# A change to a kernel

A Trainium2 kernel in raw Bass. Each change is traced through the code before it is run; then its result is given, and at the end why.

## The inputs

From the reference program:

~~~python
kernel_name = 'mk_recurrent_d1_jaxref_r4_e008f3'
_drawn_inputs = setup_inputs
def setup_inputs(seed: int=0):
    np.random.seed(seed)
    _w = jnp.asarray
    def _L0_attn_setup():
        import jax, jax.numpy as jnp
        import numpy as np
        D_MODEL = 256
        N_STATE = 256
        def _ssm_scan(A, B_x):
            a = jnp.broadcast_to(A, B_x.shape)
            def combine(c1, c2):
                a1, b1 = c1
                a2, b2 = c2
                return (a1 * a2, a2 * b1 + b2)
            _, h = jax.lax.associative_scan(combine, (a, B_x), axis=1)
            return h
        key = jax.random.key(seed)
        k_x, k_A, k_Bw, k_Bb, k_Cw, k_Cb = jax.random.split(key, 6)
        x = jax.random.normal(k_x, (8, 512, D_MODEL), dtype=jnp.float32)
        log_A = jax.random.normal(k_A, (N_STATE,), dtype=jnp.float32) * 0.1 - 1.0
        bnd_B = 1.0 / np.sqrt(D_MODEL)
        B_w = jax.random.uniform(k_Bw, (N_STATE, D_MODEL), minval=-bnd_B, maxval=bnd_B, dtype=jnp.float32)
        B_b = jax.random.uniform(k_Bb, (N_STATE,), minval=-bnd_B, maxval=bnd_B, dtype=jnp.float32)
        bnd_C = 1.0 / np.sqrt(N_STATE)
        C_w = jax.random.uniform(k_Cw, (D_MODEL, N_STATE), minval=-bnd_C, maxval=bnd_C, dtype=jnp.float32)
        C_b = jax.random.uniform(k_Cb, (D_MODEL,), minval=-bnd_C, maxval=bnd_C, dtype=jnp.float32)
        return {'x': x, 'log_A': log_A, 'B_w': B_w, 'B_b': B_b, 'C_w': C_w, 'C_b': C_b}
    _L0_attn_in = _L0_attn_setup()
    def _L0_ffn_setup():
        import jax, jax.numpy as jnp
        import numpy as np
        B, S, H, I, E, TOP_K = (1, 512, 256, 512, 8, 2)
        key = jax.random.key(seed)
        ks = jax.random.split(key, 6)
        x = jax.random.normal(ks[0], (B, S, H), dtype=jnp.float32)
        Wr = jax.random.normal(ks[1], (H, E), dtype=jnp.float32) * (1.0 / np.sqrt(H))
        br = jnp.zeros((E,), dtype=jnp.float32)
        W1 = jax.random.normal(ks[2], (E, H, I), dtype=jnp.float32) * (1.0 / np.sqrt(H))
        W3 = jax.random.normal(ks[3], (E, H, I), dtype=jnp.float32) * (1.0 / np.sqrt(H))
        W2 = jax.random.normal(ks[4], (E, I, H), dtype=jnp.float32) * (1.0 / np.sqrt(I))
        return {'x': x, 'Wr': Wr, 'br': br, 'W1': W1, 'W3': W3, 'W2': W2}
    _L0_ffn_in = _L0_ffn_setup()
    _d = {'L0_attn_x': _L0_attn_in['x'], 'L0_attn_log_A': _L0_attn_in['log_A'], 'L0_attn_B_w': _L0_attn_in['B_w'], 'L0_attn_B_b': _L0_attn_in['B_b'], 'L0_attn_C_w': _L0_attn_in['C_w'], 'L0_attn_C_b': _L0_attn_in['C_b'], 'L0_ffn_Wr': _L0_ffn_in['Wr'], 'L0_ffn_br': _L0_ffn_in['br'], 'L0_ffn_W1': _L0_ffn_in['W1'], 'L0_ffn_W3': _L0_ffn_in['W3'], 'L0_ffn_W2': _L0_ffn_in['W2']}
    _x0 = _d['L0_attn_x']
    _d['L0_attn_x'] = jax.random.normal(jax.random.fold_in(jax.random.key(seed), 1), (8, 1024, 256), dtype=_x0.dtype)
    del _x0
    return _d
def setup_inputs(seed=0):
    import zlib
    import numpy as np
    out = dict(_drawn_inputs(seed))
    spreads = {'L0_ffn_br': (0.0, 0.293)}
    factors = {'L0_attn_log_A': 64.0, 'L0_attn_B_b': 8.0, 'L0_attn_C_b': 6.491}
    for name, (base, spread) in spreads.items():
        noise = np.random.default_rng([zlib.crc32(name.encode()), seed]).standard_normal(out[name].shape)
        drawn = base * np.exp(spread * noise) if base else spread * noise
        out[name] = jnp.asarray(drawn.astype(out[name].dtype))
    for name, factor in factors.items():
        out[name] = (out[name] * factor).astype(out[name].dtype)
    return out
~~~

## The kernel

This version passes the check below. Parts that the changes do not touch are left out, as marked.

~~~python
from contextlib import ExitStack, contextmanager
import concourse.bass as bass
from concourse import mybir
P = 128
BATCH, SEQ, D = 8, 1024, 256
E, I = 8, 512
N_STATE = 256
EPS = 1e-5
T = BATCH * SEQ
TILES = T // P
CT = 4
CHUNKS = TILES // CT
CW = CT * P
KD = D // P
ROW = D + 2
KI = I // P
KN = N_STATE // P
TW = 2 * P
PAIR_TILES = 2 * T // TW
# ... lines 20 to 26 left out
W_COLS = 2 * KD * I + KI * D
W3_AT, W2_AT = KD * I, 2 * KD * I
W_PARTS = ((0, KD * I), (W3_AT, KD * I), (W2_AT, KI * D))
LO_AT = W2_AT
# ... lines 31 to 53 left out
def loop(eng, start, end, step):
    with eng.Fori(0, (end - start) // step) as n:
        yield n * step + start
def build(nc, x, log_A, B_w, B_b, C_w, C_b, Wr, br, W1, W3, W2, out):
    f32, f32r, bf16, i32 = mybir.dt.float32, mybir.dt.float32r, mybir.dt.bfloat16, mybir.dt.int32
    ALU, ACT, AX = mybir.AluOpType, mybir.ActivationFunctionType, mybir.AxisListType
    x_v = x.rearrange("b (j p) d -> p (b j) d", p=P)
    out_v = out.rearrange("b (j p) d -> p (b j) d", p=P)
    xn_rows = nc.dram_tensor("xn_rows", [T + TW, ROW], f32).ap()
    xn_v = xn_rows[0:T, 0:D].rearrange("(j p) d -> p j d", p=P)
    weights_v = xn_rows[0:T, D:ROW].rearrange("(j p) k -> p j k", p=P)
    y_rows = nc.dram_tensor("y_rows", [T + TW, D], f32).ap()
    y_v = y_rows[0:T, :].rearrange("(j p) d -> p j d", p=P)
    ctx = ExitStack()
    with ctx:
        def sb(name, shape, dt, where=ctx):
            return where.enter_context(nc.sbuf_tensor(name, shape, dt))
        def sem(name):
            return ctx.enter_context(nc.semaphore(name))
        x_kept = sb("x_kept", [P, LOADED_AGAIN[0] * CT, D], f32)
        h_sb = sb("h_sb", [P, BATCH * KN * SEQ], f32)
        ident = sb("ident", [P, P], f32)
        token_idx = sb("token_idx", [P, SLOT_TILES], i32)
        choice_of = sb("choice_of", [P, SLOT_TILES], f32)
        plan = sb("plan", [P, PLAN], i32)
        token_at = sb("token_at", [P, SLOT_TILES], i32)
        weights = sb("weights", [P, TILES, 2], f32)
        A_sb = sb("A_sb", [P, KN], f32)
        Bb_sb = sb("Bb_sb", [P, KN], f32)
        late_x = ExitStack()
        x_late = sb("x_late", [P, len(LOADED_AGAIN) * CT, D], f32, late_x)
        with ExitStack() as head:
            xnT = sb("xnT", [P, CHUNKS, KD, CW], f32, head)
            scratch = sb("scratch", [P, 2 * CT * D], f32, head)
            BwT = sb("BwT", [P, KD, N_STATE], f32, head)
            Wr_sb = sb("Wr_sb", [P, KD, E], f32, head)
            Wr_q = sb("Wr_q", [P, KD, Q], f32, head)
            stats = sb("stats", [P, 4, CT, 6], f32, head)
            meanvar = sb("meanvar", [P, CHUNKS, CT, 2], f32, head)
            rstd = sb("rstd", [P, CHUNKS, CT], f32, head)
            shift = sb("shift", [P, CHUNKS, CT], f32, head)
            br_sb = sb("br_sb", [P, E], f32, head)
            eps_sb = sb("eps_sb", [P, 1], f32, head)
            zero_bf = sb("zero_bf", [P, 2 * SLOT_TILES], bf16, head)
        with ExitStack() as mid:
# ... lines 99 to 113 stand in the diff
            Cb_raw = sb("Cb_raw", [P, D], f32, tail)
            Cw_raw = sb("Cw_raw", [P, KD, N_STATE], f32, tail)
            CwT = sb("CwT", [P, KN * D], f32, tail)
            pad_to_weights = sb("pad_to_weights", [P, W_COLS - 2 * KN * D - 3 * D - P], f32, tail)
            yy = sb("yy", [P, CHUNKS, CT * D], f32, tail)
        late_x.close()
        with ExitStack() as odd:
            odd_raw = sb("odd_raw", [P, W_COLS], f32, odd)
            odd_W = sb("odd_W", [P, 2 * W_COLS], f32r, odd)
            odd_xh = sb("odd_xh", [P, KD * P], f32r, odd)
            odd_xl = sb("odd_xl", [P, KD * P], f32r, odd)
            odd_h = sb("odd_h", [P, I], f32, odd)
            odd_hh = sb("odd_hh", [P, I], f32r, odd)
            odd_hl = sb("odd_hl", [P, I], f32r, odd)
            odd_y = sb("odd_y", [P, D], f32, odd)
            odd_y_low = sb("odd_y_low", [P, D], f32, odd)
            odd_xg = sb("odd_xg", [P, ROW], f32, odd)
        with ExitStack() as planning:
            odd_weights = sb("odd_weights", [P, 3 * W_COLS], f32, planning)
            plan_work = sb("plan_work", [P, 2 * KD * P + 3 * I], f32, planning)
        del pad_to_weights, odd_weights
        def x_of(c):
# ... lines 136 to 142 stand in the diff
            plan_cursor[0] += cols
            assert plan_cursor[0] <= plan_work.shape[1]
            return plan_work[:, at:at + cols]
        def xn_of(c):
            home = c - SECOND_USE + FIRST_USE if c >= SECOND_USE else c
            return h_sb[:, home * CT * D:(home + 1) * CT * D].rearrange("p (t d) -> p t d", t=CT)
        def wait_home(eng, c):
            if c == SECOND_USE:
                eng.wait_ge(xn_stored[FIRST_USE // 2], 32)
                eng.wait_ge(xnT_psum, FIRST_USE + CHUNKS - SECOND_USE)
        def wait_xn(eng, c):
            eng.wait_ge(xn_dve_ready, DVE_DONE[c])
            eng.wait_ge(xn_pool_ready, POOL_DONE[c])
            eng.wait_ge(xn_act_ready, ACT_DONE[c])
        zeros = xnT[:, 2, 0, 0:ROW]
        tab = [scratch[:, n * 512:(n + 1) * 512] for n in range(4)]
        cursor = [(BATCH - 1) * KN * SEQ]
        def late(cols, dt=f32):
            at = cursor[0]
            cursor[0] += cols
            assert cursor[0] <= BATCH * KN * SEQ
            v = h_sb[:, at:at + cols]
            return v if dt == f32 else v.bitcast(dt)
        Bw_raw = xnT[:, CHUNKS - 1, 0, :].rearrange("p (k d) -> p k d", k=KN)
        root, newton = xnT[:, CHUNKS - 1, 1, 0:TILES], xnT[:, CHUNKS - 1, 1, TILES:3 * TILES]
        before = late(P)
        ones = late(P)
        before_bf, ones_bf = late(P // 2, bf16), late(P // 2, bf16)
        iota_two = late(SLOT_TILES, bf16)
        iota_f = late(SLOT_TILES)
        token_val, edge_step = late(1), late(1)
        rank_desc = late(E)
        ENDS = PAIRS + 4
        slot_ends = tab[3][:, 2 * SLOT_TILES:2 * SLOT_TILES + ENDS]
        slot_ends_lo, slot_ends_hi = late(ENDS // 2, bf16), late(ENDS // 2, bf16)
        slot, edge = slot_ends[:, 0:PAIRS], slot_ends[:, PAIRS:ENDS]
        slot_lo, edge_lo = slot_ends_lo[:, 0:PAIRS], slot_ends_lo[:, PAIRS:ENDS]
        slot_hi, edge_hi = slot_ends_hi[:, 0:PAIRS], slot_ends_hi[:, PAIRS:ENDS]
        m1, m2 = late(TILES), late(TILES)
        key = tab[3][:, 512 - TILES:512]
        chosen = tab[3][:, 0:TILES * E // 2].bitcast(bf16)
        ends, starts, base = late(E), late(E), late(E)
        total_i = late(E, i32)
        logitsT = late(2 * CW)
        def one_hot_places(flat, tiles, cols):
            return flat[:, 0:tiles * 2 * cols].rearrange("p (n c k) -> p n c k", n=tiles, k=2)
# ... lines 189 to 209 left out
        bank = [ctx.enter_context(nc.psum_tensor(f"bank{n}", [P, 512], f32)) for n in range(8)]
# ... lines 211 to 213 left out
        ps_gate, ps_up, ps_xT, ps_y = (bank[0], bank[1]), (bank[2], bank[3]), bank[4], (bank[5], bank[7])
# ... lines 215 to 224 left out
        xn_dve_ready, xn_pool_ready, xn_act_ready = sem("xn_dve_ready"), sem("xn_pool_ready"), sem("xn_act_ready")
# ... lines 226 to 234 left out
        onehot_ready, onehot_used, table_psum, tables_ready = sem("onehot_ready"), sem("onehot_used"), sem("table_psum"), sem("tables_ready")
# ... lines 236 to 243 left out
        ident_r_ready = sem("ident_r_ready")
# ... lines 245 to 248 left out
        xT_psum, xh_ready, xl_ready = sem("xT_psum"), sem("xh_ready"), sem("xl_ready")
        gate_psum, up_psum, silu_ready, h_ready = sem("gate_psum"), sem("up_psum"), sem("silu_ready"), sem("h_ready")
        hh_ready, hl_ready = sem("hh_ready"), sem("hl_ready")
# ... lines 252 to 266 left out
        def w_part(n, low, of=W_sb):
            at, cols = W_PARTS[n]
            if n == 2:
                return of[:, 2 * at:2 * (at + cols)].rearrange("p (k s d) -> p k s d", k=KI, s=2)[:, :, low, :]
            return of[:, low * LO_AT + at:low * LO_AT + at + cols]
        def raw_part(n, of=raw):
            at, cols = W_PARTS[n]
            return of[:, at:at + cols].rearrange("p (k d) -> p k d", k=KI) if n == 2 else of[:, at:at + cols]
        W_v = (W1.rearrange("e (k p) i -> p e k i", p=P), W3.rearrange("e (k p) i -> p e k i", p=P),
               W2.rearrange("e (k p) d -> p e k d", p=P))
        def load_w(eng, n, e, to=raw):
            at, cols = W_PARTS[n]
            k = W_v[n].shape[2]
            source = W_v[n][:, e, :, :] if isinstance(e, int) else W_v[n][:, bass.ds(e, 1), :, :].rearrange("p e k i -> p (e k) i")
            return eng.dma_start(to[:, at:at + cols].rearrange("p (k i) -> p k i", k=k), source)
# ... lines 282 to 285 left out
        def _(eng):
# ... lines 287 to 297 left out
            def zero_rows():
# ... lines 299 to 302 left out
                for rows in (xn_rows, y_rows):
                    cols = rows.shape[1]
                    eng.dma_start(rows[T:T + TW, :].rearrange("(t p) d -> p t d", p=P),
                                  zeros[:, 0:cols].unsqueeze(1).broadcast_to([P, 2, cols])).then_inc(rows_zeroed, 16)
# ... lines 307 to 323 left out
            for n, (at, cols, b) in enumerate(LAST_PARTS):
                t, j = slice(at // D, (at + cols) // D), (CHUNKS - 1) * CT + at // D
                eng.wait_ge(out_ready, 2 * CHUNKS - 1 + n)
                eng.dma_start(out_v[:, j:j + cols // D, :], x_of(CHUNKS - 1)[:, t, :]).then_inc(out_stored, 16)
            eng.wait_ge(out_stored, 16 * (CHUNKS - 1 + len(LAST_PARTS)))
        @block.gpsimd
        def _(eng):
# ... lines 331 to 357 left out
            for c in range(CHUNKS):
                wait_apart(eng, rstd_ready, LN_GROUP[c] + 1)
                wait_home(eng, c)
                for t in POOL_TILES[c]:
                    last = eng.tensor_scalar(xn_of(c)[:, t, :], x_of(c)[:, t, :], meanvar[:, c, t, 0:1], rstd[:, c, t:t + 1],
                                             ALU.subtract, ALU.mult)
# ... lines 364 to 372 left out
            eng.tensor_tensor(w2, w2, w1, ALU.subtract).then_inc(weights_ready, 1)
            eng.wait_ge(pairs_ready, 1)
            def count(out, numbers, limits):
                n = numbers.shape[1]
                each = compared[:, 0:n * E].rearrange("p (n e) -> p n e", e=E)
                link(eng.tensor_tensor(each, numbers.unsqueeze(2).broadcast_to([P, n, E]),
                                       limits.unsqueeze(1).broadcast_to([P, n, E]), ALU.subtract))
# ... lines 380 to 395 left out
            def switches_of(a, b):
                now, just_now = switches[:, a + 1:b + 1], switches[:, a:b]
                switched = plan_f[:, SWITCH_AT + a:SWITCH_AT + b]
                link(eng.tensor_tensor(switched, now, just_now, ALU.subtract))
# ... lines 400 to 404 left out
            link(eng.tensor_tensor(pair_starts, pair_ends, pairs, ALU.subtract))
# ... lines 406 to 431 left out
            eng.tensor_tensor(token_step, token_step, trash, ALU.subtract).then_inc(token_step_ready, 1)
# ... lines 433 to 446 left out
            def odd_experts():
                link(eng.tensor_tensor(odds_before, odd_ends, odd_of, ALU.subtract))
# ... lines 449 to 456 left out
                link(eng.tensor_tensor(same, place.unsqueeze(2).broadcast_to([P, E, E]), place_of.unsqueeze(1).broadcast_to([P, E, E]), ALU.subtract))
# ... lines 458 to 489 left out
            def add_rows(rows, y):
                return eng.indirect_dma_start(out=y_rows, out_offset=rows, in_=y, in_offset=None, bounds_check=T + TW - 1, oob_is_err=True,
# ... lines 492 to 534 left out
        def _(eng):
# ... lines 536 to 540 left out
            def keep_xnT(c):
                eng.wait_ge(xnT_psum, c + 1)
                for k in range(KD):
                    last = eng.activation(xnT[:, c, k, :], bank[c % 2 * 2 + k][:, :], ACT.Copy)
                last.then_inc(xnT_ready, 1)
            def keep_logits(g):
# ... lines 547 to 549 left out
                eng.activation(logitsT[:, g % 2 * CW:(g % 2 + 1) * CW], ps_logitsT[:, :], ACT.Copy).then_inc(logitsT_ready, 1)
# ... lines 551 to 569 left out
            eng.activation(BwT[:, :, :], bank[5][:, :].rearrange("p (k n) -> p k n", k=KD), ACT.Copy).then_inc(BwT_ready, 1)
            eng.wait_ge(small_loaded, 64)
            eng.activation(Wr_q[:, :, 0:E], Wr_sb[:, :, :], ACT.Copy).then_inc(Wr_ready, 1)
# ... lines 573 to 597 left out
            keep_logits(CHUNKS // 4 - 1)
            for m in range(KN):
                keep_bx(BX_EARLY - 1, m)
            for pos in range(BX_EARLY, BX_BEFORE):
                if pos == BX_EARLY + 1:
                    eng.wait_ge(top2_ready, 2)
                    eng.activation(weights[:, :, 1], m2, ACT.Exp).then_inc(ratio_ready, 1)
                if pos == BX_EARLY + 2:
                    eng.activation(A_sb[:, :], A_sb[:, :], ACT.Sigmoid).then_inc(A_ready, 1)
                    eng.activation(shift[:, 0, 0:1], eps_sb[:, :], ACT.Silu)
                    eng.wait_ge(weights_ready, 1)
                    eng.dma_start(weights_v, weights[:, :, :], allow_slow_non_contiguous=True).then_inc(w_stored, 16)
                for m in range(KN):
                    keep_bx(pos, m)
            for pos in range(BX_BEFORE, BX_AFTER):
                for m in range(KN):
                    keep_bx(pos, m)
            def high(n):
                eng.activation(w_part(n, 0), raw_part(n), ACT.Copy).then_inc(w_high[n], 1)
            def switch_at(i):
                if isinstance(i, int) and i == XG_RING:
                    eng.wait_ge(plan_ready, 6)
                return planned(eng, SWITCH_AT + i, E - 1)
            def load_next(n, switch):
                e = planned(eng, PAIR_EXPERT_AT + switch, E - 1)
                wait_apart(eng, w_low[n], switch)
                load_w(eng, n, e).then_inc(raw_loaded[n], 16)
            def high_if(switch, n):
                with eng.If(switch > 0):
                    eng.wait_ge(raw_loaded[n], switch * 16 + 16)
                    high(n)
                    for m in ((), (0, 1), (2,))[n]:
                        load_next(m, switch + 1)
            eng.wait_ge(xn_dve_ready, DVE_DONE[CHUNKS - 1])
            eng.wait_ge(xn_pool_ready, POOL_DONE[CHUNKS - 1])
            eng.activation(ident_r[:, :], ident[:, :], ACT.Copy).then_inc(ident_r_ready, 1)
            eng.wait_ge(table_psum, 1)
            for n in range(3):
                eng.wait_ge(raw_loaded[n], 16)
                high(n)
            eng.wait_ge(tables_ready, 1)
            eng.wait_ge(choice_ready, 1)
            eng.wait_ge(plan_ready, 4)
            for pos in range(BX_AFTER, CHUNKS - 1):
                for m in range(KN):
                    keep_bx(pos, m)
# ... lines 644 to 650 stand in the diff
                eng.wait_ge(gate_psum, 2 * i + (n + 1))
# ... lines 652 to 658 stand in the diff
                    eng.activation(y_low[:, t, :], ps_y[t][:, D:2 * D], ACT.Identity, scale=w_slot[:, bass.ds(2 * i + t, 1)]).then_inc(y_low_ready, 1)
            def keep_C():
                eng.wait_ge(c_loaded, 48)
                eng.wait_ge(rows_cleared, 1)
                eng.activation(Cb_rows[CB_ROWS[1]:CB_ROWS[1] + 1, 0:D], Cb_raw[CB_ROWS[1]:CB_ROWS[1] + 1, :], ACT.Copy).then_inc(Cb_hi_ready, 1)
                for n in range(2):
                    eng.activation(Cb_rows[0:1, n * D:(n + 1) * D], Cb_raw[0:1, :], ACT.Copy).then_inc(Cb_ready, 1)
                eng.wait_ge(CwT_psum, 1)
                eng.activation(CwT[:, :], bank[6][:, :], ACT.Copy).then_inc(CwT_ready, 1)
            def odd_load(j):
                wait_apart(eng, odd_plan_ready, 1)
                if not isinstance(j, int) or j:
                    wait_apart(eng, odd_w_low, 3 * j)
                e = planned(eng, ODD_EXPERT_AT + j, E - 1)
                for n in range(3):
                    load_w(eng, n, e, odd_raw).then_inc(odd_raw_loaded, 16)
            def odd_high(j, n):
                eng.wait_ge(odd_raw_loaded, 48 * j + 48)
                eng.activation(w_part(n, 0, odd_W), raw_part(n, odd_raw), ACT.Copy).then_inc(odd_w_high, 1)
            def odd_piece(n, j):
                if n == 4:
                    eng.wait_ge(odd_xT_psum, j + 1)
                    eng.activation(odd_xh[:, :], ps_odd[:, 0:KD * P], ACT.Copy).then_inc(odd_xh_ready, 1)
                elif n in (5, 6):
                    eng.wait_ge(odd_up_psum, 2 * j + (n - 4))
                    eng.activation(odd_h[:, (n - 5) * D:(n - 4) * D], ps_odd[:, 0:D], ACT.Silu).then_inc(odd_silu_ready, 1)
                elif n == 7:
                    eng.wait_ge(odd_hT_psum, j + 1)
                    eng.activation(odd_hh[:, :], ps_odd[:, :], ACT.Copy).then_inc(odd_hh_ready, 1)
            def odd_keep_y_low(j):
                eng.wait_ge(odd_weighed, j + 1)
                eng.wait_ge(odd_done, j + 1)
                eng.activation(odd_y_low[:, :], ps_odd[:, D:2 * D], ACT.Identity, scale=w_slot[:, 2 * PAIR_TILES:2 * PAIR_TILES + 1]).then_inc(odd_y_low_ready, 1)
            def expert_step(i, n, y=True, gate=True, xT=True, odd=None, odd_ended=None):
                r = n % 2
                if y:
                    switch = switch_at(i)
                if xT:
                    switch_next = switch_at(i + 2)
                if y:
                    eng.wait_ge(tile_done, i)
                    keep_y_low(i - 1)
                    high_if(switch, 2)
                if odd_ended is not None:
                    odd_keep_y_low(odd_ended)
# ... lines 704 to 722 left out
            x_high(0, first_xh)
# ... lines 724 to 763 left out
        def _(eng):
# ... lines 765 to 804 left out
            def scale_one():
                while scaled[0] < can_scale[0] and not DVE_TILES[scaled[0]]:
                    scaled[0] += 1
                if scaled[0] < can_scale[0]:
                    c = scaled[0]
                    wait_home(eng, c)
                    for t in DVE_TILES[c]:
                        last = eng.tensor_scalar(xn_of(c)[:, t, :], x_of(c)[:, t, :], meanvar[:, c, t, 0:1], rstd[:, c, t:t + 1],
                                                 ALU.subtract, ALU.mult)
# ... lines 814 to 837 left out
            def top2(a, b):
# ... lines 839 to 849 left out
                eng.tensor_tensor(m2[:, at], m2[:, at], m1[:, at], ALU.subtract).then_inc(top2_ready, 1)
# ... lines 851 to 864 left out
            link(eng.tensor_tensor(T3, T0, counts, ALU.subtract))
# ... lines 866 to 870 left out
            link(eng.tensor_tensor(starts, ends, halves_of, ALU.subtract))
# ... lines 872 to 891 left out
            def one_hots(out, index, tiles, cols):
                iota = iota_two[:, 0:2 * cols].rearrange("p (c k) -> p c k", k=2).unsqueeze(1).broadcast_to([P, tiles, cols, 2])
                two = index.rearrange("p (n k) -> p n k", k=2).unsqueeze(2).broadcast_to([P, tiles, cols, 2])
# ... lines 895 to 899 left out
                def compare_hi():
                    one_hots(R_ring[r], slot_hi[:, at], BATCH_TILES, SLOT_TILES)
                link(one_hots(L_ring[r], slot_lo[:, at], BATCH_TILES, P), compare_hi)
                flat = L_ring[r].rearrange("p n c k -> p (n c k)")
                eng.tensor_scalar(flat, flat, token_val, None, ALU.mult).then_inc(onehot_ready, 1)
            def edge_tiles():
                one_hots(edge_R, edge_hi, 2, SLOT_TILES)
            link(one_hots(edge_L, edge_lo, 2, P), edge_tiles)
            last_edges = edge_L[:, 1, :, 1]
            eng.tensor_scalar(last_edges, last_edges, edge_step, None, ALU.mult).then_inc(edges_ready, 1)
            batch(0)
            eng.wait_ge(hist_psum, 1)
            eng.tensor_copy(hist, ps_hist[:, 0:SLOT_TILES]).then_inc(hist_ready, 1)
            batch(1)
            batch(2)
            eng.wait_ge(cum_psum, 1)
            link(eng.tensor_tensor_scan(t0, ones[:, 0:1].broadcast_to([P, SLOT_TILES]), ps_cum[:, SLOT_TILES:2 * SLOT_TILES], 0.0, ALU.mult, ALU.add))
            link(eng.tensor_tensor(t0, t0, ps_cum[:, SLOT_TILES:2 * SLOT_TILES], ALU.subtract))
            eng.tensor_tensor(cum, t0, ps_cum[:, 0:SLOT_TILES], ALU.add).then_inc(cum_ready, 1)
            for b in range(3, BATCHES):
                batch(b)
            eng.wait_ge(token_step_ready, 1)
            eng.wait_ge(table_psum, 1)
            first, second = ps_val[:, 0:SLOT_TILES], ps_val[:, SLOT_TILES:2 * SLOT_TILES]
            link(eng.tensor_copy(val, first))
            link(eng.tensor_tensor(val, val, second, ALU.add))
            link(eng.scalar_tensor_tensor(out=t0, in0=val, scalar=1.0, in1=token_step, op0=ALU.is_ge, op1=ALU.mult))
            link(eng.tensor_tensor(val, val, trash, ALU.add))
            eng.tensor_tensor(token_idx[:, :], t0, val, ALU.add).then_inc(tables_ready, 1)
            eng.tensor_scalar(choice_of[:, :], second, 1.0, None, ALU.is_ge).then_inc(choice_ready, 1)
            def low(n):
                eng.tensor_tensor(w_part(n, 1), raw_part(n), w_part(n, 0).bitcast(f32), ALU.subtract).then_inc(w_low[n], 1)
            def switch_at(i):
                if isinstance(i, int) and i == XG_RING:
                    eng.wait_ge(plan_ready, 6)
                return planned(eng, SWITCH_AT + i, E - 1)
            def low_if(switch, n):
                with eng.If(switch > 0):
                    eng.wait_ge(w_high[n], switch + 1)
                    low(n)
            def weigh(at, rows, column):
                return eng.scalar_tensor_tensor(out=w_slot[:, at], in0=rows[:, D + 1:D + 2], scalar=choice_of[:, bass.ds(column, 1)],
                                                in1=rows[:, D:D + 1], op0=ALU.mult, op1=ALU.add)
            def x_low(i, q, high=xh, low=xl):
                if isinstance(i, int) and i == XG_RING:
# ... lines 945 to 951 stand in the diff
            odd_slot = slice(2 * PAIR_TILES, 2 * PAIR_TILES + 1)
            def odd_low(j, n):
                eng.wait_ge(odd_w_high, 3 * j + (n + 1))
                eng.tensor_tensor(w_part(n, 1, odd_W), raw_part(n, odd_raw), w_part(n, 0, odd_W).bitcast(f32), ALU.subtract).then_inc(odd_w_low, 1)
            def odd_piece(n, j):
                if n == 4:
                    if isinstance(j, int):
                        eng.wait_ge(odd_plan_ready, 2)
                    column = planned(eng, COLUMN_AT + PAIR_TILES + j, SLOT_TILES - 1)
                    eng.wait_ge(odd_xh_ready, j + 1)
                    eng.tensor_tensor(odd_xl[:, :], ps_odd[:, 0:KD * P], odd_xh[:, :].bitcast(f32), ALU.subtract).then_inc(odd_xl_ready, 1)
                    weigh(odd_slot, odd_xg, column).then_inc(odd_weighed, 1)
                elif n in (5, 6):
                    half = odd_h[:, (n - 5) * D:(n - 4) * D]
                    eng.wait_ge(odd_silu_ready, 2 * j + (n - 4))
                    eng.tensor_tensor(half, half, ps_odd[:, D:2 * D], ALU.mult).then_inc(odd_h_ready, 1)
                elif n == 7:
                    eng.wait_ge(odd_hh_ready, j + 1)
                    eng.tensor_tensor(odd_hl[:, :], ps_odd[:, :], odd_hh[:, :].bitcast(f32), ALU.subtract).then_inc(odd_hl_ready, 1)
            def odd_add_y(j):
                eng.wait_ge(odd_y_low_ready, j + 1)
                if not isinstance(j, int) or j:
                    eng.wait_ge(odd_stored, 16 * j)
                eng.scalar_tensor_tensor(out=odd_y[:, :], in0=ps_odd[:, 0:D], scalar=w_slot[:, odd_slot], in1=odd_y_low[:, :], op0=ALU.mult,
                                         op1=ALU.add).then_inc(odd_y_ready, 1)
            def mul_up(i, n):
                eng.wait_ge(silu_ready, 2 * i + (n + 1))
                eng.wait_ge(up_psum, 2 * i + (n + 1))
                half = hbuf[:, n * 512:(n + 1) * 512]
                eng.tensor_tensor(half, half, ps_up[n][:, :], ALU.mult).then_inc(h_ready, 1)
# ... lines 982 to 988 stand in the diff
                    if stored is not None and t == 0:
                        eng.wait_ge(y_stored[r], stored)
                    last = eng.scalar_tensor_tensor(out=y_sb[:, r, t, :], in0=ps_y[t][:, 0:D], scalar=w_slot[:, bass.ds(2 * i + t, 1)],
                                                    in1=y_low[:, t, :], op0=ALU.mult, op1=ALU.add)
                last.then_inc(y_ready, 1)
            def expert_step(i, n, stored=None, switched=True, w2=True, gate=True, xT=True, odd=None, odd_ended=None):
                r = n % 2
                if switched:
                    low_if(switch_at(i), 2)
                if w2:
                    add_y(i - 1, 1 - r, stored)
                if odd_ended is not None:
                    odd_add_y(odd_ended)
                if odd is not None:
                    odd_piece(n, odd)
                if not gate:
                    return
                if xT:
                    switch_next = switch_at(i + 2)
                mul_up(i + 1, 0)
                if xT:
                    low_if(switch_next, 0)
                mul_up(i + 1, 1)
                if xT:
                    x_low(i + 2, (n + 2) % XG_RING)
                h_low(i + 1, 1 - r, 0)
                if xT:
                    low_if(switch_next, 1)
                h_low(i + 1, 1 - r, 1)
                if odd is not None and n in (2, 3, 4):
                    odd_low(odd, n - 2)
            eng.wait_ge(first_asked, 1)
            for n in range(2):
                eng.wait_ge(w_high[n], 1)
                low(n)
            eng.wait_ge(choice_ready, 1)
            eng.wait_ge(plan_ready, 4)
            def count(out, numbers, limits, scratch):
                n, of = numbers.shape[1], limits.shape[1]
                each = scratch[:, 0:n * of].rearrange("p (n e) -> p n e", e=of)
                link(eng.tensor_tensor(each, numbers.unsqueeze(2).broadcast_to([P, n, of]), limits.unsqueeze(1).broadcast_to([P, n, of]), ALU.is_ge))
                eng.tensor_reduce(out, each, AX.X, ALU.add).then_inc(counts_ready, 1)
            switch = switch_at(0)
            for n in range(2):
                low_if(switch, n)
            x_low(0, 0, first_xh, first_xl)
# ... lines 1035 to 1040 left out
            low(2)
# ... lines 1042 to 1088 left out
            link(eng.tensor_tensor(Cb_rows[low_row, D:2 * D], Cb_raw[low_row, :], Cb_rows[low_row, 0:D].bitcast(f32), ALU.subtract))
            eng.tensor_tensor(Cb_rows[low_row, 0:D], Cb_raw[low_row, :], Cb_rows[low_row, 0:D].bitcast(f32), ALU.subtract).then_inc(Cb_ready, 1)
            expert_step(last, GROUP - 1, 16 * (last - 7) + in_ring(GROUP - 1), gate=False, xT=False)
            add_y(last, 1, 16 * (last - 7) + in_ring(GROUP))
            def apply(c, at, cols, b, done):
                two = yy[:, c, at:at + cols]
                eng.wait_ge(s_psum, done)
                eng.tensor_tensor(two, two, bank[b][:, 0:cols], ALU.mult).then_inc(u_ready, 1)
            def add_x(c, at, cols, done):
# ... lines 1098 to 1100 left out
                x_g = x_of(c).rearrange("p t d -> p (t d)")[:, at:at + cols]
                eng.tensor_tensor(x_g, yy[:, c, at:at + cols], x_g, ALU.add).then_inc(out_ready, 1)
# ... lines 1103 to 1111 left out
            for n, (at, cols, b) in enumerate(LAST_PARTS):
                apply(c, at, cols, b, 2 * c + 1 + n)
                if n == 0:
                    add_x(c - 1, 512, 512, 2 * c)
                add_x(c, at, cols, 2 * c + 1 + n)
        @block.tensor
        def _(eng):
            eng.wait_ge(consts_ready, 1)
            eng.wait_ge(bw_loaded, 16)
            for k in range(KD):
# ... lines 1122 to 1124 left out
            def transpose_xn(c):
# ... lines 1126 to 1128 left out
                for k in range(KD):
# ... lines 1130 to 1132 left out
            def router(g):
# ... lines 1134 to 1138 left out
                for k in range(KD):
                    for q in range(4):
                        last = eng.matmul(ps_logitsT[q * Q:(q + 1) * Q, :], Wr_q[:, k, :], xnT[:, 4 * g + q, k, :],
                                          start=k == 0, stop=k == KD - 1)
# ... lines 1143 to 1151 left out
            def bx_half(pos, m, between=lambda n: None, ks=range(KD)):
# ... lines 1153 to 1161 left out
                for k in ks:
                    last = eng.matmul(bank[b][:, :], BwT[:, k, m * P:(m + 1) * P], xnT[:, c, k, :], start=k == 0, stop=k == KD - 1)
                    if k == KD - 1:
                        last.then_inc(bx_psum, 1)
                    between(m * KD + k)
# ... lines 1167 to 1196 left out
            eng.wait_ge(slots_ready, 1)
            for g in range(4):
                last = eng.transpose(ps_edges[:, g * P:(g + 1) * P], tab[0][:, g * P:(g + 1) * P], ident[:, :])
            last.then_inc(edges_psum, 1)
            bx_half(BX_EARLY + 3, 1)
            make_bx(BX_EARLY + 4)
            eng.wait_ge(edges_ready, 1)
            for g in range(4):
                last = eng.matmul(ps_hist[:, 0:SLOT_TILES], edge_L[:, g // 2, :, g % 2], edge_R[:, g // 2, :, g % 2], start=g == 0, stop=g == 3)
            last.then_inc(hist_psum, 1)
            eng.matmul(ps_val[:, 0:2 * SLOT_TILES], zero_bf[:, 0:P], zero_bf[:, :], start=True, stop=False)
            def cumulate():
                eng.wait_ge(hist_ready, 1)
                eng.matmul(ps_cum[:, 0:SLOT_TILES], before, hist, start=True, stop=False)
                eng.matmul(ps_cum[:, 0:SLOT_TILES], ident[:, :], hist, start=False, stop=True)
                eng.matmul(ps_cum[:, SLOT_TILES:2 * SLOT_TILES], ones, hist, start=True, stop=True).then_inc(cum_psum, 1)
            def invert(b):
                eng.wait_ge(onehot_ready, b + 1)
                for n in range(BATCH_TILES):
                    for k in range(2):
                        last = eng.matmul(ps_val[:, k * SLOT_TILES:(k + 1) * SLOT_TILES], L_ring[b % OH_RING][:, n, :, k],
                                          R_ring[b % OH_RING][:, n, :, k], start=False, stop=False)
                last.then_inc(onehot_used, 1)
            for pos in range(BX_BEFORE, BX_AFTER):
                def some_batches(n):
                    at, of = (pos - BX_BEFORE) * KN * KD + n, (BX_AFTER - BX_BEFORE) * KN * KD
                    for b in range(at * BATCHES // of, (at + 1) * BATCHES // of):
                        invert(b)
                        if b == 0:
                            cumulate()
                make_bx(pos, between=some_batches)
            eng.matmul(ps_val[:, 0:2 * SLOT_TILES], zero_bf[:, 0:P], zero_bf[:, :], start=False, stop=True).then_inc(table_psum, 1)
            for pos in range(BX_AFTER, CHUNKS - 1):
                make_bx(pos)
            bx_half(CHUNKS - 1, 0)
            def transpose_x(r, loaded):
                eng.wait_ge(xg_loaded[r], loaded)
                for k in range(KD):
                    for t in range(2):
                        last = eng.transpose(ps_xT[:, k * TW + t * P:k * TW + (t + 1) * P].bitcast(f32r),
                                             xg[:, r, t, k * P:(k + 1) * P].bitcast(f32r), ident_r[:, :])
                last.then_inc(xT_psum, 1)
            def product(o, w_at, done, high_x=xh, low_x=xl):
                for m in range(KI):
                    part = o[m // 2][:, m % 2 * TW:(m % 2 + 1) * TW]
# ... lines 1242 to 1248 stand in the diff
                    if m % 2:
                        last.then_inc(done, 1)
            def gate(i):
                eng.wait_ge(silu_ready, 2 * i)
                eng.wait_ge(xl_ready, i + 1)
                product(ps_gate, 0, gate_psum)
            def up(i):
                eng.wait_ge(h_ready, 2 * i)
                eng.wait_ge(hl_ready, 2 * i)
                product(ps_up, W3_AT, up_psum)
            def down(i, r, first=False):
                eng.wait_ge(hl_ready, 2 * i + 2)
                if first:
                    eng.wait_ge(h_ready, 3)
                else:
                    eng.wait_ge(y_ready, i)
# ... lines 1265 to 1271 stand in the diff
            def odd_transpose_x(j):
                eng.wait_ge(odd_xg_loaded, 16 * j + 16)
                if not isinstance(j, int) or j:
                    eng.wait_ge(odd_y_ready, j)
                for k in range(KD):
                    last = eng.transpose(ps_odd[:, k * P:(k + 1) * P].bitcast(f32r), odd_xg[:, k * P:(k + 1) * P].bitcast(f32r), ident_r[:, :])
                last.then_inc(odd_xT_psum, 1)
            def odd_gate_up(j, half):
                if half:
                    eng.wait_ge(odd_h_ready, 2 * j + 1)
                else:
                    eng.wait_ge(odd_xl_ready, j + 1)
                    eng.wait_ge(odd_w_low, 3 * j + 2)
                for n, w_at in enumerate((0, W3_AT)):
                    part = ps_odd[:, n * D:(n + 1) * D]
                    for k in range(KD):
                        at = w_at + k * I + half * D
                        x_h, x_l = odd_xh[:, k * P:(k + 1) * P], odd_xl[:, k * P:(k + 1) * P]
                        high, low = odd_W[:, at:at + D], odd_W[:, LO_AT + at:LO_AT + at + D]
                        eng.matmul(part, x_h, high, start=k == 0, stop=False)
                        eng.matmul(part, x_h, low, start=False, stop=False)
                        last = eng.matmul(part, x_l, high, start=False, stop=k == KD - 1)
                last.then_inc(odd_up_psum, 1)
            def odd_transpose_h(j):
                eng.wait_ge(odd_h_ready, 2 * j + 2)
                for k in range(KI):
                    last = eng.transpose(ps_odd[:, k * P:(k + 1) * P], odd_h[:, k * P:(k + 1) * P], ident[:, :])
                last.then_inc(odd_hT_psum, 1)
            def odd_down(j):
                eng.wait_ge(odd_hl_ready, j + 1)
                eng.wait_ge(odd_w_low, 3 * j + 3)
                for k in range(KI):
                    at = 2 * (W2_AT + k * D)
                    eng.matmul(ps_odd[:, :], odd_hh[:, k * P:(k + 1) * P], odd_W[:, at:at + 2 * D], start=k == 0, stop=False)
                    last = eng.matmul(ps_odd[:, 0:D], odd_hl[:, k * P:(k + 1) * P], odd_W[:, at:at + D], start=False, stop=k == KI - 1)
                last.then_inc(odd_done, 1)
            def odd_piece(n, j):
                if n == 3:
                    odd_transpose_x(j)
                elif n in (4, 5):
                    odd_gate_up(j, n - 4)
                elif n == 6:
                    odd_transpose_h(j)
                elif n == 7:
                    odd_down(j)
            def transpose_C():
                eng.wait_ge(c_loaded, 48)
                eng.wait_ge(odd_y_ready, ODD_TILES)
                for m in range(KN):
                    for k in range(KD):
# ... lines 1322 to 1327 left out
            eng.wait_ge(xl_ready, 1)
            product(ps_gate, 0, gate_psum, first_xh, first_xl)
            transpose_x(1, 32)
            eng.wait_ge(bx_ready, 2 * CHUNKS)
            product(ps_up, W3_AT, up_psum, first_xh, first_xl)
# ... lines 1333 to 1352 left out
            def states_out(c):
                h_g = h_half(c // 2 * 2, c % 2)
                last_chunk = c == CHUNKS - 1
                for n, (at, cols, b) in enumerate(LAST_PARTS if last_chunk else ((0, 2 * D, S_BANKS[c % 4][0]), (2 * D, 2 * D, S_BANKS[c % 4][1]))):
# ... lines 1357 to 1359 left out
                    eng.matmul(bank[b][:, 0:cols], pick[:, :], Cb_rows[:, 0:cols], start=True, stop=False)
                    for t in range(at // D, (at + cols) // D):
                        o = bank[b][:, t * D - at:(t + 1) * D - at]
                        for m in range(KN):
                            last = eng.matmul(o, h_g[:, m, t * P:(t + 1) * P], CwT[:, m * D:(m + 1) * D],
                                              start=False, stop=(t + 1) * D == at + cols and m == KN - 1)
# ... lines 1366 to 1391 left out
~~~

## The check

Each version is built for the chip and then run in the instruction-level simulator with its race detector on. The run must end, and the outputs must be finite and agree with the reference within bounds. A version can fail by a data race, a semaphore race, a deadlock, NaN or inf, wrong values, a read of memory that it has not written, or a refusal by the build. The simulator fills memory that was never written with NaN and refuses most reads of bytes that still belong to an earlier tile.

## Change 1, to the kernel above

~~~diff
--- before.py
+++ after.py
@@ -99,15 +99,12 @@
             raw = sb("raw", [P, W_COLS], f32, mid)
             W_sb = sb("W_sb", [P, 2 * W_COLS], f32r, mid)
             xg = sb("xg", [P, XG_RING, 2, ROW], f32, mid)
-            xh = sb("xh", [P, KD * TW], f32r, mid)
-            xl = sb("xl", [P, KD * TW], f32r, mid)
             hbuf = sb("hbuf", [P, KI * TW], f32, mid)
-            hh = sb("hh", [P, 2, KI * TW], f32r, mid)
-            hl = sb("hl", [P, 2, KI * TW], f32r, mid)
+            parts = sb("parts", [P, 5360], f32r, mid)
             y_sb = sb("y_sb", [P, Y_RING, 2, D], f32, mid)
             y_low = sb("y_low", [P, 2, D], f32, mid)
+            ident_r = sb("ident_r", [P, P], f32r, mid)
             w_slot = sb("w_slot", [P, SLOT_TILES], f32, mid)
-            ident_r = sb("ident_r", [P, P], f32r, mid)
         with ExitStack() as tail:
             pick = sb("pick", [P, P], f32r, tail)
             Cb_rows = sb("Cb_rows", [P, 2 * D], f32r, tail)
@@ -136,7 +133,14 @@
             first = LOADED_AGAIN[0]
             x_c, at = (x_kept, c) if c < first else (x_late, c - first)
             return x_c[:, at * CT:(at + 1) * CT, :]
-        first_xh, first_xl = (odd_W[:, n * KD * TW:(n + 1) * KD * TW] for n in range(2))
+        X_STEP, H_STEP = 288, 1040
+        def x_part(at):
+            return parts[:, at:at + KD * X_STEP].rearrange("p (k n) -> p k n", k=KD)[:, :, 0:TW]
+        def h_part(at):
+            return [parts[:, at + r * H_STEP:at + r * H_STEP + KI * TW] for r in range(2)]
+        xh, xl = x_part(32), x_part(672)
+        hh, hl = h_part(1232), h_part(3296)
+        first_xh, first_xl = (odd_W[:, n * KD * TW:(n + 1) * KD * TW].rearrange("p (k n) -> p k n", k=KD) for n in range(2))
         plan_cursor = [0]
         def plan_place(cols):
             at = plan_cursor[0]
@@ -644,7 +648,7 @@
             keep_bx(CHUNKS - 1, 0)
             def x_high(i, to=xh):
                 eng.wait_ge(xT_psum, i + 1)
-                eng.activation(to[:, :], ps_xT[:, :], ACT.Copy).then_inc(xh_ready, 1)
+                eng.activation(to, ps_xT[:, :].rearrange("p (k n) -> p k n", k=KD), ACT.Copy).then_inc(xh_ready, 1)
             def silu(i, n):
                 if not isinstance(i, int) or i:
                     eng.wait_ge(hl_ready, 2 * i + (n - 1))
@@ -652,7 +656,7 @@
                 eng.activation(hbuf[:, n * 512:(n + 1) * 512], ps_gate[n][:, :], ACT.Silu).then_inc(silu_ready, 1)
             def h_high(i, r, n):
                 eng.wait_ge(h_ready, 2 * i + (n + 1))
-                eng.activation(hh[:, r, n * 512:(n + 1) * 512], hbuf[:, n * 512:(n + 1) * 512], ACT.Copy).then_inc(hh_ready, 1)
+                eng.activation(hh[r][:, n * 512:(n + 1) * 512], hbuf[:, n * 512:(n + 1) * 512], ACT.Copy).then_inc(hh_ready, 1)
             def keep_y_low(i):
                 eng.wait_ge(slot_weighed, i + 1)
                 for t in range(2):
@@ -945,7 +949,7 @@
                     eng.wait_ge(plan_ready, 6)
                 column = planned(eng, COLUMN_AT + i, SLOT_TILES - 2)
                 eng.wait_ge(xh_ready, i + 1)
-                eng.tensor_tensor(low[:, :], ps_xT[:, :], high[:, :].bitcast(f32), ALU.subtract).then_inc(xl_ready, 1)
+                eng.tensor_tensor(low, ps_xT[:, :].rearrange("p (k n) -> p k n", k=KD), high.bitcast(f32), ALU.subtract).then_inc(xl_ready, 1)
                 for t in range(2):
                     last = weigh(bass.ds(2 * i + t, 1), xg[:, q, t, :], column + t)
                 last.then_inc(slot_weighed, 1)
@@ -982,7 +986,7 @@
             def h_low(i, r, n):
                 cols = slice(n * 512, (n + 1) * 512)
                 eng.wait_ge(hh_ready, 2 * i + (n + 1))
-                eng.tensor_tensor(hl[:, r, cols], hbuf[:, cols], hh[:, r, cols].bitcast(f32), ALU.subtract).then_inc(hl_ready, 1)
+                eng.tensor_tensor(hl[r][:, cols], hbuf[:, cols], hh[r][:, cols].bitcast(f32), ALU.subtract).then_inc(hl_ready, 1)
             def add_y(i, r, stored):
                 for t in range(2):
                     eng.wait_ge(y_low_ready, 2 * i + (t + 1))
@@ -1242,7 +1246,7 @@
                     for k in range(KD):
                         at = w_at + k * I + m * P
                         high, low = W_sb[:, at:at + P], W_sb[:, LO_AT + at:LO_AT + at + P]
-                        x_h, x_l = high_x[:, k * TW:(k + 1) * TW], low_x[:, k * TW:(k + 1) * TW]
+                        x_h, x_l = high_x[:, k, :], low_x[:, k, :]
                         eng.matmul(part, high, x_h, start=k == 0, stop=False)
                         eng.matmul(part, low, x_h, start=False, stop=False)
                         last = eng.matmul(part, high, x_l, start=False, stop=k == KD - 1)
@@ -1265,7 +1269,7 @@
                 for t in range(2):
                     for k in range(KI):
                         at = 2 * (W2_AT + k * D)
-                        h_h, h_l = (h[:, r, k * TW + t * P:k * TW + (t + 1) * P] for h in (hh, hl))
+                        h_h, h_l = (h[r][:, k * TW + t * P:k * TW + (t + 1) * P] for h in (hh, hl))
                         eng.matmul(ps_y[t][:, :], h_h, W_sb[:, at:at + 2 * D], start=k == 0, stop=False)
                         last = eng.matmul(ps_y[t][:, 0:D], h_l, W_sb[:, at:at + D], start=False, stop=k == KI - 1)
                 last.then_inc(tile_done, 1)
~~~

### Trace

1. The diff, in order.
 - SBUF `mid`: `xh`, `xl`, `hh`, `hl` (512 + 512 + 2048 + 2048 = 5120 columns) become one `parts` of 5360 f32r columns. `hbuf` now precedes them, and `ident_r` and `w_slot` swap.
 - Views `x_part`, `h_part`; `first_xh`, `first_xl` become 3-D views of `odd_W`.
 - ACT `x_high`, `h_high`: new output views.
 - DVE `x_low`, `h_low`: new views.
 - PE `product`, `down`: new operand slices.
 - No semaphore or bank changes.

2. Do the views inside `parts` overlap? KD = 2, TW = 256, KI·TW = 1024. `x_part(32)` slices 32:608, cut to 32:288 and 320:576. `x_part(672)` slices 672:1248, cut to 672:928 and 960:1216. `h_part(1232)` gives 1232:2256 and 2272:3296. `h_part(3296)` gives 3296:4320 and 4336:5360. The uncut `xl` slice reaches past 1232, but `[:, :, 0:TW]` stops its last element at 1215. The last `hl` column is 5359, the end of the tensor. Disjoint and in bounds.

3. Do writers and readers agree on the order of elements? `x_high` copies `ps_xT` as (k n), and `transpose_x` writes `ps_xT[:, k*TW + t*P ...]`, so row k holds tokens t·128 onward. `product` reads `high_x[:, k, :]`, 256 unit-step columns, the same data as the old `k*TW:(k+1)*TW`. For tile 0, `first_xh` has k step 256 in `odd_W` columns 0:512 and `first_xl` in 512:1024; the same expressions serve both layouts. `hh[r]` keeps 1024 contiguous columns; `h_high` for n = 0, 1 fills 0:512 and 512:1024, and `down` reads k·256 + t·128, at most 896:1024. All match.

4. Are the operands legal? ACT reads PSUM and writes SBUF in [128, 2, 256] with equal shapes. DVE `x_low` has one PSUM input and one SBUF input, within the limit of one PSUM tensor input per VectorE instruction in the Trainium skill (PSUM page). Partition dim 0 is untouched; the k step of 288 columns stays within a partition row, as the SBUF page requires. `bitcast(f32)` on a strided view keeps element size; the passing `w_part(2, 0).bitcast(f32)` is strided too, and step counts are unchanged at 4 bytes. The list index `hh[r]` needs a Python integer: `r = n % 2` in `expert_step` comes from a Python n, shown by `y_stored[r]` on DVE. The PE calls of `down` are left out.

5. Overlays are the real question: `mid` reuses the region of `head`. Head columns: `xnT` 0:16384, `scratch` to 18432, `BwT` to 18944, `Wr_sb` to 18960, `Wr_q` (Q = 32, four row groups of `ps_logitsT`) to 19024, `stats` to 19120, `meanvar` to 19248, `rstd` to 19312, `shift` to 19376, `br_sb` to 19384, then `eps_sb` and `zero_bf`. XG_RING, Y_RING and SLOT_TILES are not printed. With rings of 4 and 2 and about 136 slots, the new order is `hbuf` 11280:12304, `parts` 12304:17664, `y_sb` to 18688, `y_low` to 19200, `ident_r` to 19328, `w_slot` to about 19464. These figures are an estimate; the growth is 240 columns, 960 bytes. On them `mid` still ends below the end of `head`, near 19520, so no new peak arises.

6. `ident_r` is written earliest of the moved names. Does it trample live head data? On the estimate it covers `meanvar` 19200:19248, all of `rstd`, and `shift` 19312:19328. The lines before it are `wait_ge(xn_dve_ready, DVE_DONE[CHUNKS - 1])` and `wait_ge(xn_pool_ready, POOL_DONE[CHUNKS - 1])`; these cover the scalings on DVE and Pool that read `meanvar` and `rstd`. ACT's own scalings and its dummy `activation(shift[:, 0, 0:1], eps_sb, ACT.Silu)` precede it on ACT. keep_bx work between them exchanges semaphores with PE, and that orders ACT's own accesses before this write. `br_sb` and `zero_bf` lie above 19376, outside it. With the old order, the last 128 columns would instead have lain on `zero_bf`, still read by PE until `table_psum`; the swap puts `w_slot` there.

7. Is `w_slot` over `br_sb`, `eps_sb` and `zero_bf` safe? Its first writer is `weigh` in `x_low(0, ...)` on DVE. DVE has already passed `eng.wait_ge(table_psum, 1)`, whose increment sits on the last printed matmul with `zero_bf`, after all the invert work. It also passes `xh_ready` 1, which follows ACT's Silu read of `eps_sb`. Router bias use precedes the last of the top2 work, which feeds all the tables. Closed.

8. `xh` for tile 1 and `hbuf` lie over `xnT` chunks 11 to 12. Can PE still be reading those for bx? `x_high(1)` waits `xT_psum` 2, set by `transpose_x(1, 32)`, and `wait_ge(bx_ready, 2 * CHUNKS)` follows it on PE. PE would deadlock there unless bx half 32 were issued earlier in its queue. The gate product and `transpose_x(1, 32)` stand directly before that wait, so the last half comes either in the left-out lines before the gate or earlier. Matmuls complete in program order (Trainium skill, TensorE page), so both `gate_psum` 1, which guards `silu(0, ...)`, and `xT_psum` 2 follow every read of `xnT`. `hh` and `hl` come later still.

9. `y_sb` and `y_low` now cover `BwT` and the stats. `keep_y_low(0)` waits on `tile_done` 1 in the step, and `add_y` waits on `y_low_ready`; both follow all bx matmuls on PE. `h_low` writing the upper part of `parts` into `scratch` 16640:17664 waits on `hh_ready`, after the table work on DVE and PE. Pool uses of `tab` are left out.

10. The tail `yy` spans 3072:19456, over everything moved. It takes rows of `y_rows`, and any chunk of tokens needs every expert's scatter-add, so it cannot be loaded before the last `w_slot` and `ident_r` reads; the loads themselves are left out. `raw` and its `tail` counterparts have not moved.

11. Weighing: the address arithmetic is disjoint, the layouts agree on both sides, and handshakes are unchanged. The riskiest new access is `ident_r` over `rstd` and `shift`, closed by the `xn_dve_ready` and `xn_pool_ready` waits and, for ACT's own accesses, by its semaphore exchange with PE. Remaining doubt lies in unseen sizes and unseen users of the scratch region. The forecast is a pass.

Verdict before the run: it passes the check (chance of passing: 86 in 100).

### Result

The version passed the check. It also gave the right result on a Trainium2 chip.

## Why change 1 passed

A near version failed with a data race:

~~~text
RaceCondition: Single-core race (core 0)
WRITE(ident_r) without proper synchronization with prior op READ(zero_bf) which is PE instruction #381, but this WRITE is only synchronized with PE instructions through #372.
Prior Instruction I-11036 :  PE Matmult out=[dt.float32@bank7_set:[[512, 128], [1, 272]]] in=[dt.bfloat16@zero_bf_set:[[272, 128], [1, 272]], dt.bfloat16@zero_bf_set:[[272, 128], [1, 128]]] start_tensor_calc=False stop_tensor_calc=True tile_size=(128, 128) tile_position=(0, 0)  update:S[table_psum]++1
[cut]
~~~

From that version to this one (the hunks that bear on the fault; 4 others are left out):

~~~diff
--- before.py
+++ after.py
@@ -101,9 +101,9 @@
             xg = sb("xg", [P, XG_RING, 2, ROW], f32, mid)
             hbuf = sb("hbuf", [P, KI * TW], f32, mid)
-            parts = sb("parts", [P, 5488], f32r, mid)
+            parts = sb("parts", [P, 5360], f32r, mid)
             y_sb = sb("y_sb", [P, Y_RING, 2, D], f32, mid)
             y_low = sb("y_low", [P, 2, D], f32, mid)
+            ident_r = sb("ident_r", [P, P], f32r, mid)
             w_slot = sb("w_slot", [P, SLOT_TILES], f32, mid)
-            ident_r = sb("ident_r", [P, P], f32r, mid)
         with ExitStack() as tail:
             pick = sb("pick", [P, P], f32r, tail)
~~~

The easiest break was `ident_r` landing on `zero_bf`. ACT writes `ident_r` before its `eng.wait_ge(table_psum, 1)`; PE's last matmul reading `zero_bf` is the one that raises `table_psum`. Directly ahead of that write stand the waits on `xn_dve_ready` and `xn_pool_ready`; no printed ACT wait before it is on `table_psum`.

The near version's message names this pair: `WRITE(ident_r)` against the closing matmul, PE #381, with order known only through #372. There `ident_r` was last in `mid`, behind `w_slot` and a `parts` of 5488.

The swap and the smaller `parts` together keep it right. `zero_bf_set` spans 272 bf16 columns, so SLOT_TILES is 136. With guessed XG_RING 4, Y_RING 2 and Q 32, `ident_r` now covers columns 19200:19328 and `zero_bf` 19392:19528. `w_slot` takes 19328:19464; its first writer, `weigh`, follows DVE's own `eng.wait_ge(table_psum, 1)`. On the same estimate the near `ident_r` lay at 19464:19592, reaching `zero_bf`; the original's lay at 19096:19224, below it.

The rule comes from the code and the message: a write over reused bytes that another engine has read needs a wait that covers their last read. The shrink to 5360 without the swap would leave `ident_r` at 19336:19464, and the swap at 5488 would put it at 19328:19456; on the same estimate both still lie on `zero_bf` (neither was run).

The trace in hindsight. Steps 6 and 7 decided it, naming the pair that the near version raced on. Step 6, "the last 128 columns would instead have lain on `zero_bf`", is off: on the same estimate 72 of the 128 do, most of the rest on `shift`, `br_sb` and `eps_sb`. Step 10, "over everything moved", is off too: `yy` ends at 19456, `w_slot` at 19464. Step 7 leaves out the 48 columns of `shift` under `w_slot`. Step 9 names too little: on the trace's figures 768 of the 1024 columns of `y_sb` lie on `scratch`, and `hl[0]` also reaches `scratch`, at 16384:16624. Steps 5 to 10 rest on guessed rings and Q; the message confirms SLOT_TILES 136. Steps 6 to 10 also lean on left-out lines: ACT's own scalings, router bias, the last bx half, Pool's use of `tab`, the `yy` loads. The pass settles these for the simulator, and the chip gave the right result.

To carry over. When a buffer grows in a region laid over an earlier one, recompute which old tensor each later buffer now covers, and check that its first writer waits for that tensor's last reader; declaration order alone can decide it.
